# A change to a kernel

A Trainium2 kernel in raw Bass. Each change is traced through the code before it is run; then its result is given, and at the end why.

## The inputs

From the reference program:

~~~python
kernel_name = 'mk_sandwich_d1_jaxref_r8_877b7d'
~~~

The reference program's inputs, by name, type and shape:

~~~text
L0_attn_x: float32 [1, 2048, 128]
L0_attn_W0: float32 [128, 128]
L0_attn_Wkv: float32 [256, 128]
L0_attn_bkv: float32 [256]
L0_attn_eta: float32 []
L0_ffn_Wqkv: float32 [6, 128, 3072]
L0_ffn_q_scale: float32 [6, 64]
L0_ffn_k_scale: float32 [6, 64]
L0_ffn_Wo: float32 [6, 1024, 128]
L0_ffn_ln_g: float32 [6, 128]
L0_ffn_ln_b: float32 [6, 128]
L0_ffn_W1: float32 [6, 128, 682]
L0_ffn_b1: float32 [6, 682]
L0_ffn_W2: float32 [6, 341, 128]
L0_ffn_b2: float32 [6, 128]
~~~

## The kernel

This version passes the check below. Parts that the changes do not touch are left out, as marked.

~~~python
from contextlib import ExitStack
import concourse.bass as bass
from concourse import mybir
F32 = mybir.dt.float32
BF16 = mybir.dt.bfloat16
I32 = mybir.dt.int32
ALU = mybir.AluOpType
ACT = mybir.ActivationFunctionType
AX = mybir.AxisListType
P = 128
TOKENS = 2048
TILES = TOKENS // P
LAYERS = 6
QUAD = 4
GROUPS = TILES // QUAD
STEPS = LAYERS * TILES
LASTG = (LAYERS - 1) * GROUPS
ALLG = LAYERS * GROUPS
HEADS, HD, WIN = 16, 64, 32
NWIN = P // WIN
KEYS = 2 * WIN
PAIRS = HEADS // 2
HID = 341
HBLK = [(0, 128), (128, 128), (256, HID - 256)]
EPS = 1e-5
QK_SCALE = 8.0
LEVELS = 7
SEED = float(0x5F3759DF)
RA, RB, RC, RD, R4 = 0.4517456106905988, 1.5027395617164994, 2.121015328620893, 0.7667312148036857, 0.2740586127947685
ROUNDS = LEVELS - 1
BLK = P // 2
UNITS = [(0, 2), (2, 2), (4, 4), (8, 4), (12, 4)]
R_A = 4
WHOLE_P = []
WHOLE_H = []
NRING = 4
LOAD_M = 15
LOAD_W = 8
def group_at(s, lag):
    n = s - lag
    return n // QUAD if n >= 0 and n % QUAD == 0 and n // QUAD < ALLG else -1
def chunk_at(s, j):
    return QUAD * (s + 1) + j if 0 <= s < GROUPS - 1 else -1
def unit_at(s, lag):
    u = s - lag + 2
    return u if 1 <= u < len(UNITS) else -1
def build(nc, x_d, wvT_d, w0T_d, bv_d, eta_d, wqk_d, scale_d, mvT_d, wo_d, w1_d, w2_d, par_d,
          ident_d, rep_d, mask_d, rope_d, kfac_d, level_d, out_d):
    ctx = ExitStack()
    with ctx:
        def sb(name, shape, dt=F32):
            return ctx.enter_context(nc.sbuf_tensor(name, shape, dt))
        def sem(name):
            return ctx.enter_context(nc.semaphore(name))
        ident = sb("ident", [P, P])
        rep16 = sb("rep16", [P, P], BF16)
        mask16 = sb("mask16", [P, 2, 512], BF16)
        rope = sb("rope", [P, TILES, 4 * HD])
        kfac = sb("kfac", [P, 1])
        qk_scales = sb("qk_scales", [P, LAYERS, 4 * HD])
        wqk = sb("wqk", [P, 2, 2 * HEADS * HD])
        neg_half = sb("neg_half", [P, QUAD])
        eps = sb("eps", [P, QUAD])
# ... lines 64 to 67 left out
        x1 = sb("x1", [P, 2, 1 + TILES, HD])
# ... lines 69 to 74 left out
        par = sb("par", [P, LAYERS, 8])
# ... lines 76 to 92 left out
        xf = sb("xf", [P, 2, QUAD, HD])
        xh = sb("xh", [P, 512])
        xnT = xh
# ... lines 96 to 113 left out
        def quads(t):
            return t.rearrange("p (g k n) -> p g k n", k=QUAD, n=P)
# ... lines 116 to 134 left out
        def c_u(c):
            return x0S[:, c * P + 1:c * P + 1 + P]
        psq = ctx.enter_context(nc.psum_tensor("psq", [P, 1024], F32))
        pss = ctx.enter_context(nc.psum_tensor("pss", [P, 1024], F32))
        ring = [ctx.enter_context(nc.psum_tensor(f"ring{i}", [P, 512], F32)) for i in range(NRING)]
        blocks = [t[:, 512 * i:512 * i + 512].rearrange("p (o k n) -> p o k n", o=2, k=QUAD) for t in (psq, pss) for i in range(2)]
        rblock = [t[:, 0:256].rearrange("p (k n) -> p k n", k=QUAD) for t in ring]
        BOTH = [slice(0, BLK), slice(BLK, P)]
        LO, HI = BOTH
# ... lines 144 to 158 left out
        filled = [sem(f"filled{b}") for b in range(NRING)]
        freed = [sem(f"freed{b}") for b in range(NRING)]
        pk_done, pq_done = sem("pk_done"), sem("pq_done")
        rope_k, rope_q, sum_k, sum_q = sem("rope_k"), sem("rope_q"), sem("sum_k"), sem("sum_q")
        sq_k, sq_q, ss_k, ss_q = sem("sq_k"), sem("sq_q"), sem("ss_k"), sem("ss_q")
        ssc_ready, seed_ready, rg_ready, rb_ready, rs_ready, rf_ready, rp_ready, rn_ready, qn_k, qn_q = (
            sem(n) for n in ("ssc_ready", "seed_ready", "rg_ready", "rb_ready", "rs_ready", "rf_ready", "rp_ready",
                             "rn_ready", "qn_k", "qn_q"))
        pt_ready = sem("pt_ready")
        tab_ready, kprev_ready = sem("tab_ready"), sem("kprev_ready")
        s_ready, mx_ready, p_shifted, exp_done = sem("s_ready"), sem("mx_ready"), sem("p_shifted"), sem("exp_done")
        den_ready, rden_ready, p_ready = sem("den_ready"), sem("rden_ready"), sem("p_ready")
        xf_ready = sem("xf_ready")
        bst_ready, mv_ready, vare_ready, rstd_ready = sem("bst_ready"), sem("mv_ready"), sem("vare_ready"), sem("rstd_ready")
        xh_ready, mrs_ready, nmr_ready = sem("xh_ready"), sem("mrs_ready"), sem("nmr_ready")
        f_stats, f_var, f_rstd, f_norm, f_out, s_out = (
            sem(n) for n in ("f_stats", "f_var", "f_rstd", "f_norm", "f_out", "s_out"))
        NCONST, NTABLES = 3, 6
        def wait(eng, s, value):
            if isinstance(value, int) and value <= 0:
                return
            eng.wait_ge(s, value)
        ring_uses = [0]
        place = {}
        def take(what, n):
            use = ring_uses[0]
            ring_uses[0] = use + 1
            place[what, n] = use % NRING, use // NRING
            return place[what, n]
        block = ctx.enter_context(nc.Block())
        @block.tensor
        def _(pe):
            mm, tr = nc.tensor.matmul, nc.tensor.transpose
            wait(pe, s_const, 16 * NCONST)
            def project(t, n):
                tile, l = t % TILES, t // TILES
                if n in WHOLE_P:
                    return mm(psq[:, 512 * (n % 2):512 * (n % 2) + 512], x0S[:, tile * P:tile * P + P],
                              wqk[:, l % 2, 512 * n:512 * n + 512], start=True, stop=True)
                for w in range(NWIN):
                    last = mm(psq[WIN * w:WIN * w + WIN, 512 * (n % 2):512 * (n % 2) + 512],
                              x0S[:, tile * P + WIN * w:tile * P + WIN * w + WIN],
                              wqk[:, l % 2, 512 * n:512 * n + 512], start=True, stop=True)
                return last
            def halves_turned(banks, src, blocks=8):
                for blk in range(blocks):
                    for r in range(2):
                        rows = slice(64 * r, 64 * r + 64)
                        last = tr(banks[r][:, 64 * blk:64 * blk + 64], src(blk)[rows], ident[rows, rows])
                        if blk == blocks - 1:
                            last.then_inc(filled[ring.index(banks[r])], 1)
            def turn(banks, t, first):
                halves_turned(banks, lambda blk: qa[:, t % 2, (first + blk) * P:(first + blk) * P + P])
            def values(bank, t, w):
                tile, l = t % TILES, t // TILES
                for g in range(4):
                    last = mm(bank[WIN * g:WIN * g + WIN, :], x0S[:, tile * P + WIN * w:tile * P + WIN * w + WIN],
                              mh[:, l % 2, g, :, :].rearrange("p j n -> p (j n)"), start=True, stop=True)
                return last
            def mask(t):
                for g in range(4):
                    for r in range(2):
                        rows = slice(HD * r, HD * r + HD)
                        mm(pss[WIN * g:WIN * g + WIN, 512 * r:512 * r + 512], rep16[rows, WIN * g:WIN * g + WIN],
                           mask16[rows, int(t % TILES == 0), :], start=True, stop=False)
            def scores(t, half):
                for w in range(NWIN):
                    for g in range(4):
                        for r in range(2):
                            rows, pair = slice(HD * r, HD * r + HD), 4 * half + g
                            col = 512 * r + 256 * half + KEYS * w
                            last = mm(pss[WIN * g:WIN * g + WIN, col:col + KEYS], qT[rows, pair, WIN * w:WIN * w + WIN],
                                      kT[rows, t % 2, pair, WIN * w:WIN * w + KEYS],
                                      start=False, stop=(half == 1 and w == NWIN - 1))
                return last
            def mix(bank, t, part):
                for b in (2 * part, 2 * part + 1):
                    for half in range(2):
                        for w in range(NWIN):
                            slot, v_w = (t % 2, w - 1 + half) if w + half > 0 else ((t + 1) % 2, NWIN - 1)
                            last = mm(bank[WIN * w:WIN * w + WIN, 0:P],
                                      pT[:, half, b * P + WIN * w:b * P + WIN * w + WIN],
                                      u4[:, slot, v_w, b * P:b * P + P],
                                      start=(b == 0 and half == 0), stop=(b == 3 and half == 1))
                return last
            def hidden(bank, k, gate):
                h0, n = HBLK[k]
                col = h0 + gate * HID
                if (k, gate) in WHOLE_H:
                    return mm(bank[0:n, :], w1[:, col:col + n], xnT[:, :], start=True, stop=True)
                for c in range(0, n, WIN):
                    m = min(WIN, n - c)
                    last = mm(bank[c:c + m, :], w1[:, col + c:col + c + m], xnT[:, :], start=True, stop=True)
                return last
            def narrow(bank):
                for k in range(QUAD):
                    for j, (h0, n) in enumerate(HBLK):
                        n += j == 2
                        for w in range(NWIN):
                            rows = slice(WIN * w, WIN * w + WIN)
                            last = mm(bank[rows, k * P:k * P + P], uT[0:n, j, k * P + WIN * w:k * P + WIN * w + WIN],
                                      w2[0:n, j, :], start=(j == 0), stop=(j == 2))
                return last
            def merge(what, l):
                banks = [take("H%d" % j, l) for j in what]
                for bank, n in banks:
                    wait(pe, freed[bank], n)
                for k in range(4):
                    for j, (bank, n) in zip(what, banks):
                        rows = slice(HD * (j % 2), HD * (j % 2) + HD)
                        pair = 4 * (j // 2) + k
                        last = mm(ring[bank][:, k * P:k * P + P], mvT[rows, pair, :], wo[rows, pair, :], start=True, stop=True)
                        if k == 3:
                            last.then_inc(filled[bank], 1)
            def turn_in(g):
                pe.wait_ge(a_xn, g + 1)
                for k in range(QUAD):
                    last = tr(rbank[g][:, k, :], c_xn[:, g, k, :], ident[:, :])
                last.then_inc(a_tr, 1)
            def gram(g):
                pe.wait_ge(a_xT, g + 1)
                for k in range(QUAD):
                    for o in range(2):
                        for p in range(2):
                            last = mm(blocks[g][BOTH[p], o, k, :], c_xT[:, g, k, BOTH[p]], c_xT[:, g, k, BOTH[p ^ o]],
                                      start=True, stop=True)
                last.then_inc(a_gram, 1)
# ... lines 286 to 314 left out
            def targets(g):
                wait(pe, s_const, 16 * NCONST)
                for k in range(QUAD):
                    last = mm(rbank[g][:, k, :], c_xT[:, g, k, :], wvT, start=True, stop=True)
                last.then_inc(a_V, 1)
            def apply_x(g):
                bank, n = take("pT", g)
                pe.wait_ge(a_m, 4 * ROUNDS - 4 + g + 1)
                wait(pe, freed[bank], n)
                for k in range(QUAD):
                    last = mm(rbank[bank][:, k, :], c_xn[:, g, k, :], c_inv[:, g, k, :], start=True, stop=True)
                last.then_inc(filled[bank], 1)
            def apply_v(g):
                bank, n = take("qp", g)
                wait(pe, freed[bank], n)
                for k in range(QUAD):
                    last = mm(rbank[bank][:, k, :], c_inv[:, g, k, :], x0T[:, QUAD * g + k, :], start=True, stop=True)
                last.then_inc(filled[bank], 1)
            def chain_w(c):
                bank, n = take("cw", c)
                if c % QUAD == 0:
                    pbank, m = place["pT", c // QUAD]
                    pe.wait_ge(freed[pbank], m + 1)
                if c > 0:
                    dbank, m = place["cd", c - 1]
                    pe.wait_ge(freed[dbank], m + 1)
                wait(pe, freed[bank], n)
                mm(ring[bank][:, 0:P], c_pT[c // QUAD][:, c % QUAD, :], wT[:, :], start=True, stop=True).then_inc(filled[bank], 1)
            def chain_d(c):
                bank, n = take("cd", c)
                wbank, m = place["cw", c]
                pe.wait_ge(freed[wbank], m + 1)
                wait(pe, freed[bank], n)
                mm(ring[bank][:, 0:P], c_xn[:, c // QUAD, c % QUAD, :], c_u(c), start=True, stop=True).then_inc(filled[bank], 1)
            def features(u):
                bank, n = take("C", u)
                t0, size = UNITS[u]
                pe.wait_ge(l_done[1], u + 1)
                wait(pe, freed[bank], n)
                for k in range(size):
                    last = tr(ring[bank][:, k * P:k * P + P], x0T[:, t0 + k, :], ident[:, :])
                last.then_inc(filled[bank], 1)
# ... lines 357 to 407 left out
            for s in range(STEPS + 20):
                if chunk_at(s - 1, 1) >= 0:
                    chain_w(chunk_at(s - 1, 1))
                i = group_at(s, 14)
                if i >= 0:
                    bank, n = take("G2", i)
                    wait(pe, freed[bank], n)
                    hidden(ring[bank], 2, 1).then_inc(filled[bank], 1)
                t = s - 5
                if 0 <= t < STEPS:
                    bank, n = take("U3", t)
                    wait(pe, freed[bank], n)
                    values(ring[bank], t, 3).then_inc(filled[bank], 1)
# ... lines 421 to 441 left out
                    pe.wait_ge(sq_k, t + 1)
                    project(t, 0)
                    project(t, 1).then_inc(pq_done, 1)
                i = group_at(s, 14)
                if i >= 0:
                    bank, n = take("A1", i)
                    wait(pe, freed[bank], n)
                    hidden(ring[bank], 1, 0).then_inc(filled[bank], 1)
                i = group_at(s, 12)
                if i >= 0:
                    banks = [take("F0", i), take("F1", i)]
                    pe.wait_ge(xh_ready, i + 1)
                    for bank, n in banks:
# ... lines 455 to 457 left out
                if 0 <= t < STEPS:
                    bank, n = take("Y", t)
                    wait(pe, freed[bank], n)
                    pe.wait_ge(pt_ready, t + 1)
                    ubank, m = place["U3", t]
                    pe.wait_ge(freed[ubank], m + 1)
                    mix(ring[bank], t, 0)
                i = group_at(s, 13)
                if i >= 0:
                    bank, n = take("G0", i)
                    for r in range(2):
                        nbank, m = place["F%d" % r, i]
# ... lines 470 to 482 left out
                if 0 <= t < STEPS:
                    bank, n = place["Y", t]
                    mix(ring[bank], t, 1).then_inc(filled[bank], 1)
                i = group_at(s, 13)
                if i >= 0:
                    bank, n = take("A0", i)
                    wait(pe, freed[bank], n)
                    hidden(ring[bank], 0, 0).then_inc(filled[bank], 1)
                t = s - 3
                if 0 <= t < STEPS:
                    bank, n = take("U0", t)
                    if t % TILES == 0:
                        for j in range(QUAD):
# ... lines 496 to 498 left out
                    values(ring[bank], t, 0).then_inc(filled[bank], 1)
                if chunk_at(s - 1, 3) >= 0:
                    chain_d(chunk_at(s - 1, 3))
                i = group_at(s, 15)
                if i >= 0:
                    bank, n = take("Z", i)
                    if i % GROUPS == 0:
                        pe.wait_ge(w2_ready, 32 * (i // GROUPS + 1))
                    abank, m = place["A2", i]
                    pe.wait_ge(freed[abank], m + 1)
                    wait(pe, freed[bank], n)
                    narrow(ring[bank]).then_inc(filled[bank], 1)
                i = group_at(s, 14)
                if i >= 0:
                    bank, n = take("A2", i)
                    wait(pe, freed[bank], n)
                    hidden(ring[bank], 2, 0).then_inc(filled[bank], 1)
                t = s - 3
                if 0 <= t < STEPS:
                    bank, n = take("U1", t)
                    wait(pe, freed[bank], n)
                    values(ring[bank], t, 1).then_inc(filled[bank], 1)
# ... lines 521 to 526 left out
                        if j == 0:
                            pe.wait_ge(mw_ready, 32 * (l + 1))
                        merge((j, j + 1), l)
                i = group_at(s, 13)
                if i >= 0:
                    bank, n = take("G1", i)
                    wait(pe, freed[bank], n)
                    hidden(ring[bank], 1, 1).then_inc(filled[bank], 1)
# ... lines 535 to 578 left out
        def _(dve):
            v = nc.vector
            v.memset(neg_half[:, :], -0.5)
            v.memset(eps[:, :], EPS)
            v.memset(x1[:, :, 0, :], 0.0)
            v.memset(ss[:, :, 1], 1e-24)
            v.memset(x0S[:, 0:1], 0.0)
            v.memset(uT[:, 2, :], 1.0)
            v.memset(rcon[:, 0:1], -RA)
            v.memset(rcon[:, 1:2], -RC)
            v.memset(coef[:, :], 0.0).then_inc(s_cv, 1)
            for g in range(GROUPS):
# ... lines 591 to 632 left out
            def chain_u(c):
                bank, n = place["cw", c]
                if c % QUAD == 0:
                    qbank, m = place["qp", c // QUAD]
                    dve.wait_ge(freed[qbank], m + 1)
                dve.wait_ge(filled[bank], n + 1)
                v.tensor_tensor(c_u(c), ring[bank][:, 0:P], c_u(c), ALU.subtract).then_inc(freed[bank], 1)
            def chain_W(c):
                bank, n = place["cd", c]
                dve.wait_ge(filled[bank], n + 1)
                v.scalar_tensor_tensor(wT[:, :], ring[bank][:, 0:P], coef[:, 1:2], wT[:, :], ALU.mult,
                                       ALU.add).then_inc(freed[bank], 1)
            def result(u):
                t0, size = UNITS[u]
                bank, n = place["cd", t0 + size - 1]
                dve.wait_ge(freed[bank], n + 1)
                rows = x0T[:, t0:t0 + size, :]
                v.tensor_tensor(rows, rows, x0S[:, t0 * P + 1:t0 * P + 1 + size * P].rearrange("p (k n) -> p k n", n=P),
                                ALU.add).then_inc(l_y, 1)
                dve.wait_ge(l_y, u + 1)
                for k in range(size):
                    last = v.bn_stats(lbst[:, k, :], x0T[:, t0 + k, :])
                last.then_inc(l_bst[0], 1)
                dve.wait_ge(l_bst[0], u + 1)
                wait(dve, l_nmr[0], u)
                for k in range(size):
                    last = v.bn_aggr(lmv[:, 0, k, :], lbst[:, k, :])
                last.then_inc(l_mv[0], 1)
# ... lines 661 to 692 left out
            for s in range(STEPS + 20):
# ... lines 694 to 704 left out
                if 0 <= t < STEPS:
# ... lines 706 to 709 left out
                        dve.wait_ge(filled[bank], n + 1)
                    v.tensor_tensor(a3[t % 2][:, 0:16, :], q3,
                                    tab[:, t % 2, 0, :].unsqueeze(1).broadcast_to([P, HEADS, HD]), ALU.mult)
                i = group_at(s, 14)
                if i >= 0:
                    bank, n = place["A1", i]
                    dve.wait_ge(filled[bank], n + 1)
                    gbank, m = place["G1", i]
                    dve.wait_ge(freed[gbank], m + 1)
                    rows = HBLK[1][1]
                    v.scalar_tensor_tensor(uT[0:rows, 1, :], ring[bank][0:rows, :], par[0:rows, i // GROUPS, 3:4],
                                           uT[0:rows, 1, :], ALU.add, ALU.mult).then_inc(freed[bank], 1)
                if chunk_at(s - 1, 2) >= 0:
                    chain_W(chunk_at(s - 1, 2))
                t = s - 1
                if 0 <= t < STEPS:
                    wait(dve, sum_q, t)
                    v.tensor_tensor(b4[:, 0:16], q4[:, :, ::-1, :],
                                    tab[:, t % 2, 1, :].rearrange("p (a d) -> p a d", a=2).unsqueeze(1)
                                    .broadcast_to([P, HEADS, 2, HD // 2]), ALU.mult).then_inc(rope_q, 1)
                t = s - 5
                if 0 <= t < STEPS:
# ... lines 732 to 749 left out
                if 0 <= t < STEPS:
                    dve.wait_ge(sq_k, t + 1)
                    wait(dve, ssc_ready, t)
                    v.tensor_reduce(ss[:, 16:32, 0], sq[:, 1, :].rearrange("p (h d) -> p h d", d=HD),
                                    AX.X, ALU.add).then_inc(ss_k, 1)
                i = group_at(s, 13)
                if i >= 0:
                    bank, n = place["A0", i]
                    dve.wait_ge(filled[bank], n + 1)
                    gbank, m = place["G0", i]
                    dve.wait_ge(freed[gbank], m + 1)
                    rows = HBLK[0][1]
                    v.scalar_tensor_tensor(uT[0:rows, 0, :], ring[bank][0:rows, :], par[0:rows, i // GROUPS, 2:3],
                                           uT[0:rows, 0, :], ALU.add, ALU.mult).then_inc(freed[bank], 1)
                i = group_at(s, 17)
                if i >= LASTG:
                    g = i - LASTG
                    zbank, m = place["Z", i]
# ... lines 768 to 774 left out
                    last.then_inc(f_stats, 1)
                i = group_at(s, 9)
                if i >= 0:
                    dve.wait_ge(xf_ready, 48 * (i + 1))
                    wait(dve, mv_ready, i)
                    for k in range(QUAD):
                        last = v.bn_stats(bst[:, k, :], xf[:, :, k, :])
                    last.then_inc(bst_ready, 1)
                if chunk_at(s - 1, 3) >= 0:
                    chain_W(chunk_at(s - 1, 3))
                i = group_at(s, 14)
                if i >= 0:
                    bank, n = place["A2", i]
                    dve.wait_ge(filled[bank], n + 1)
                    gbank, m = place["G2", i]
                    dve.wait_ge(freed[gbank], m + 1)
                    rows = HBLK[2][1]
                    v.scalar_tensor_tensor(uT[0:rows, 2, :], ring[bank][0:rows, :], par[0:rows, i // GROUPS, 4:5],
                                           uT[0:rows, 2, :], ALU.add, ALU.mult).then_inc(freed[bank], 1)
                u = unit_at(s, 1)
                if u >= 2:
                    result(u)
                i = group_at(s, 19)
                if i >= LASTG:
                    g = i - LASTG
                    dve.wait_ge(f_rstd, g + 1)
# ... lines 801 to 806 left out
                    v.tensor_tensor(part, x0T[:, QUAD * g:QUAD * g + QUAD, :], part, ALU.add).then_inc(f_out, 1)
                if chunk_at(s, 0) >= 0:
                    chain_u(chunk_at(s, 0))
                i = group_at(s, 15)
                if i >= 0:
                    bank, n = place["Z", i]
                    dve.wait_ge(filled[bank], n + 1)
                    g = i % GROUPS
                    v.tensor_tensor(x0T[:, QUAD * g:QUAD * g + QUAD, :].rearrange("p k (a n) -> p k a n", a=2),
                                    ring[bank][:, :].rearrange("p (k a n) -> p k a n", k=QUAD, a=2),
                                    x1[:, :, 1 + QUAD * g:1 + QUAD * g + QUAD, :].rearrange("p a k n -> p k a n"), ALU.add).then_inc(freed[bank], 1)
                t = s - 1
                if 0 <= t < STEPS:
# ... lines 820 to 844 left out
                if 0 <= t < STEPS:
                    wait(dve, sum_k, t)
                    v.tensor_tensor(b4[:, 16:32], q4[:, :, ::-1, :],
                                    tab[:, t % 2, 3, :].rearrange("p (a d) -> p a d", a=2).unsqueeze(1)
                                    .broadcast_to([P, HEADS, 2, HD // 2]), ALU.mult).then_inc(rope_k, 1)
                t = s - 1
                if 0 <= t < STEPS:
# ... lines 852 to 870 left out
        def _(act):
            cp = nc.scalar.copy
            wait(act, s_cv, 1)
            def normal(g):
                act.wait_ge(a_rs, R_A * (g + 1))
                for k in range(QUAD):
                    t = QUAD * g + k
                    last = nc.scalar.activation(c_xn[:, g, k, :], xmid[:, t, :], ACT.Identity, bias=anmr[:, t:t + 1],
                                                scale=arstd[:, t:t + 1])
                last.then_inc(a_xn, 1)
            def turned(g):
                act.wait_ge(a_tr, g + 1)
                cp(c_xT[:, g], rbank[g]).then_inc(a_xT, 1)
            def grammed(g):
                act.wait_ge(s_cv, 3)
                act.wait_ge(a_gram, g + 1)
                nc.scalar.activation(c_g[:, g], blocks[g], ACT.Copy, scale=coef[:, 0:1]).then_inc(a_g, 1)
            def merged(j):
                bank, n = place["H%d" % j, 0]
                act.wait_ge(filled[bank], n + 1)
                cp(mh[:, 0, :, 2 * (j % 2) + j // 2, :],
                   ring[bank][:, :].rearrange("p (k n) -> p k n", k=4)).then_inc(freed[bank], 1)
            def layer_norm(u, j):
                t0, size = UNITS[u]
                act.wait_ge(l_nmr[j], u + 1)
                for k in range(size):
                    last = nc.scalar.activation(x0T[:, t0 + k, :], (x0T, xmid)[j][:, t0 + k, :], ACT.Identity,
                                                bias=lnmr[:, j, k:k + 1], scale=lrstd[:, j, k:k + 1])
                last.then_inc(l_done[j], 1)
            def featured(u):
                t0, size = UNITS[u]
                bank, n = place["C", u]
                act.wait_ge(filled[bank], n + 1)
                cp(x0S[0:64, t0 * P:(t0 + size) * P], ring[bank][0:64, 0:size * P])
                cp(x0S[64:P, t0 * P + 1:(t0 + size) * P + 1], ring[bank][64:P, 0:size * P]).then_inc(freed[bank], 1)
# ... lines 906 to 945 left out
            for s in range(STEPS + 20):
# ... lines 947 to 955 left out
                if 0 <= t < STEPS:
# ... lines 957 to 965 left out
                    wait(act, kprev_ready, t)
                    nc.scalar.copy(kT[:, t % 2, :, WIN + 64:WIN + 128],
                                   ring[bank][:, :].rearrange("p (k n) -> p k n", k=PAIRS)).then_inc(freed[bank], 1)
                i = group_at(s, 13)
                if i >= 0:
                    bank, n = place["G2", i]
                    act.wait_ge(filled[bank], n + 1)
# ... lines 973 to 976 left out
                    nc.scalar.activation(uT[0:rows, 2, :], ring[bank][0:rows, :], ACT.Gelu,
                                         bias=par[0:rows, i // GROUPS, 7:8]).then_inc(freed[bank], 1)
                t = s - 4
                if 0 <= t < STEPS:
                    bank, n = place["U3", t]
                    act.wait_ge(filled[bank], n + 1)
                    if t >= 1:
                        ybank, m = place["Y", t - 1]
                        act.wait_ge(filled[ybank], m + 1)
                    nc.scalar.copy(u4[:, t % 2, 3, :], ring[bank][:, :]).then_inc(freed[bank], 1)
                u = unit_at(s, 1)
                if u >= 0:
# ... lines 989 to 995 left out
                if 0 <= t < STEPS:
                    act.wait_ge(ssc_ready, t + 1)
                    wait(act, rn_ready, t)
                    nc.scalar.activation(rg[:, :].bitcast(I32), ssc[:, :].bitcast(I32), ACT.Copy, bias=SEED,
                                         scale=-0.5).then_inc(seed_ready, 1)
                    act.wait_ge(seed_ready, t + 1)
                    wait(act, rb_ready, t)
                    nc.scalar.activation(ra[:, :], rg[:, :], ACT.Square).then_inc(rg_ready, 1)
                t = s - 3
                if 0 <= t < STEPS:
                    bank, n = place["U2", t]
                    act.wait_ge(filled[bank], n + 1)
                    if t >= 2:
                        ybank, m = place["Y", t - 2]
                        act.wait_ge(filled[ybank], m + 1)
                    nc.scalar.copy(u4[:, t % 2, 2, :], ring[bank][:, :]).then_inc(freed[bank], 1)
                t = s - 2
                if 0 <= t < STEPS:
# ... lines 1014 to 1024 left out
                if 0 <= t < STEPS:
                    act.wait_ge(rb_ready, t + 1)
                    nc.scalar.activation(rs1[:, :], rb[:, :], ACT.Square, bias=rcon[:, 0:1]).then_inc(rs_ready, 1)
                    nc.scalar.activation(rs2[:, :], rb[:, :], ACT.Square, bias=rcon[:, 1:2]).then_inc(rs_ready, 1)
                    wait(act, rp_ready, t)
                    act.wait_ge(rs_ready, 2 * t + 1)
                    nc.scalar.activation(rf1[:, :], rs1[:, :], ACT.Copy, bias=RB)
                    act.wait_ge(rs_ready, 2 * t + 2)
                    nc.scalar.activation(rf2[:, :], rs2[:, :], ACT.Copy, bias=R4 * RD, scale=R4).then_inc(rf_ready, 1)
                i = group_at(s, 11)
                if i >= 0:
                    for r in (1, 0) if 0 == 0 else (1,):
                        bank, n = place["F%d" % r, i]
                        act.wait_ge(filled[bank], n + 1)
                    l = i // GROUPS
                    nc.scalar.activation(xnT[:, :].rearrange("p (k r n) -> p k r n", k=QUAD, r=2)[:, :, 0, :],
                                         ring[bank][:, 0:QUAD * 64].rearrange("p (k n) -> p k n", k=QUAD), ACT.Identity, bias=par[:, l, 1:2],
                                         scale=par[:, l, 0:1]).then_inc(freed[bank], 1)
                t = s - 3
                if 0 <= t < STEPS:
                    act.wait_ge(p_shifted, t + 1)
                    nc.scalar.activation(pr[:, t % 2, :], pr[:, t % 2, :], ACT.Exp, scale=QK_SCALE).then_inc(exp_done, 1)
                i = group_at(s, 12)
                if i >= 0:
                    bank, n = place["G0", i]
                    act.wait_ge(filled[bank], n + 1)
# ... lines 1051 to 1053 left out
                    rows = HBLK[0][1]
                    nc.scalar.activation(uT[0:rows, 0, :], ring[bank][0:rows, :], ACT.Gelu,
                                         bias=par[0:rows, i // GROUPS, 5:6]).then_inc(freed[bank], 1)
                i = group_at(s, 11)
                if i >= 0:
                    for r in (1, 0) if 1 == 0 else (1,):
                        bank, n = place["F%d" % r, i]
                        act.wait_ge(filled[bank], n + 1)
                    l = i // GROUPS
                    nc.scalar.activation(xnT[:, :].rearrange("p (k r n) -> p k r n", k=QUAD, r=2)[:, :, 1, :],
                                         ring[bank][:, 0:QUAD * 64].rearrange("p (k n) -> p k n", k=QUAD), ACT.Identity, bias=par[:, l, 1:2],
                                         scale=par[:, l, 0:1]).then_inc(freed[bank], 1)
                t = s - 0
                if 0 <= t < STEPS:
# ... lines 1068 to 1071 left out
                if 0 <= t < STEPS:
                    bank, n = place["U0", t]
                    act.wait_ge(filled[bank], n + 1)
                    if t >= 2:
                        ybank, m = place["Y", t - 2]
                        act.wait_ge(filled[ybank], m + 1)
                    nc.scalar.copy(u4[:, t % 2, 0, :], ring[bank][:, :]).then_inc(freed[bank], 1)
                u = unit_at(s, 2)
                if u >= 0:
                    featured(u)
                t = s - 2
                if 0 <= t < STEPS:
                    bank, n = place["U1", t]
                    act.wait_ge(filled[bank], n + 1)
                    if t >= 2:
                        ybank, m = place["Y", t - 2]
                        act.wait_ge(filled[ybank], m + 1)
                    nc.scalar.copy(u4[:, t % 2, 1, :], ring[bank][:, :]).then_inc(freed[bank], 1)
                i = group_at(s, 9)
                if i >= 0:
                    act.wait_ge(nmr_ready, i + 1)
                    if i > 0:
                        abank, m = place["A2", i - 1]
                        act.wait_ge(filled[abank], m + 1)
                    for k in range(QUAD):
                        last = nc.scalar.activation(xh[:, k * P:k * P + P].rearrange("p (a n) -> p a n", a=2), xf[:, :, k, :],
                                                    ACT.Identity, bias=nmr[:, k:k + 1], scale=rstd[:, k:k + 1])
                    last.then_inc(xh_ready, 1)
                i = group_at(s, 12)
                if i >= 0:
                    bank, n = place["G1", i]
                    act.wait_ge(filled[bank], n + 1)
# ... lines 1104 to 1107 left out
                    nc.scalar.activation(uT[0:rows, 1, :], ring[bank][0:rows, :], ACT.Gelu,
                                         bias=par[0:rows, i // GROUPS, 6:7]).then_inc(freed[bank], 1)
                u = unit_at(s, 1)
                if u >= 0:
                    layer_norm(u, 1)
                t = s - 1
                if 0 <= t < STEPS:
# ... lines 1115 to 1118 left out
                    nc.scalar.activation(kT[:, t % 2, :, 0:WIN], kT[:, (t + 1) % 2, :, P:P + WIN],
                                         ACT.Copy, scale=kfac[:, 0:1]).then_inc(kprev_ready, 1)
                i = group_at(s, 14)
                if 0 <= i < LASTG:
# ... lines 1123 to 1137 left out
        def _(pool):
# ... lines 1139 to 1141 left out
            def roots(mean_var, n, t_var, t_rstd, t_mrs, t_nmr, step, base):
                mean, var = (mean_var[:, :, k:k + 1].rearrange("p k o -> p (k o)") for k in range(2))
                g_.tensor_tensor(t_var, var, eps[:, 0:n], ALU.add).then_inc(step, 1)
                pool.wait_ge(step, base + 1)
                g_.tensor_tensor(t_rstd, t_var, neg_half[:, 0:n], ALU.pow).then_inc(step, 1)
                pool.wait_ge(step, base + 2)
                g_.tensor_tensor(t_mrs, mean, t_rstd, ALU.mult).then_inc(step, 1)
                pool.wait_ge(step, base + 3)
                return g_.tensor_scalar(t_nmr, t_mrs, -1.0, None, ALU.mult)
            def layer_norm(u, j):
                size = UNITS[u][1]
                pool.wait_ge(l_mv[j], u + 1)
                wait(pool, l_done[j], u)
                roots(lmv[:, j, 0:size, :], size, lvare[:, j, 0:size], lrstd[:, j, 0:size], lmrs[:, j, 0:size],
                      lnmr[:, j, 0:size], l_rs[j], 3 * u).then_inc(l_nmr[j], 1)
# ... lines 1157 to 1179 left out
            for s in range(0, STEPS + 20):
# ... lines 1181 to 1205 left out
                if 0 <= t < STEPS:
                    pool.wait_ge(rn_ready, t + 1)
                    pool.wait_ge(sum_k, t + 1)
                    g_.tensor_tensor(a3[t % 2][:, 16:32, :], a3[t % 2][:, 16:32, :],
                                     rn[:, 16:32].unsqueeze(2).broadcast_to([P, HEADS, HD]), ALU.mult).then_inc(qn_k, 1)
                i = group_at(s, 20)
                if i >= LASTG:
# ... lines 1213 to 1221 left out
                if 0 <= t < STEPS:
                    pool.wait_ge(rn_ready, t + 1)
                    pool.wait_ge(sum_q, t + 1)
                    g_.tensor_tensor(a3[t % 2][:, 0:16, :], a3[t % 2][:, 0:16, :],
                                     rn[:, 0:16].unsqueeze(2).broadcast_to([P, HEADS, HD]), ALU.mult).then_inc(qn_q, 1)
                t = s - 5
                if 0 <= t < STEPS:
# ... lines 1229 to 1249 left out
        def _(sp):
            x_v = x_d.rearrange("(t p) d -> p t d", p=P)
            def load_x(g):
                sp.dma_start(xmid[:, QUAD * g:QUAD * g + QUAD, :], x_v[:, QUAD * g:QUAD * g + QUAD, :]).then_inc(a_x[g], 16)
            load_x(0)
            sp.dma_start(ident[:, :], ident_d).then_inc(s_ident, 16)
            load_x(1)
            sp.dma_start(eta_bc[:, :], eta_d.partition_broadcast(P)).then_inc(s_level, 16)
# ... lines 1258 to 1266 left out
            def load_m(l):
                sp.dma_start(mvT[:, :, :], mvT_d[l]).then_inc(mw_ready, 16)
                sp.dma_start(wo[:, :, :], wo_d[l].rearrange("(a p) n -> p a n", p=P)).then_inc(mw_ready, 16)
            def load_w1(l):
                sp.dma_start(w1[:, :], w1_d[l]).then_inc(w1_ready, 16)
            def load_w2(l):
                sp.dma_start(w2[:, 0:2, :], w2_d[l, 0:256, :].rearrange("(a p) n -> p a n", p=P)).then_inc(w2_ready, 16)
                sp.dma_start(w2[0:HID + 1 - 256, 2, :], w2_d[l, 256:HID + 1, :]).then_inc(w2_ready, 16)
# ... lines 1275 to 1280 left out
            out_v = out_d.rearrange("(t p) d -> p t d", p=P)
            for s in range(STEPS + 20):
                i = group_at(s, 8)
                if i >= 0:
                    g = i % GROUPS
                    bank, n = place["Y", QUAD * i + QUAD - 1]
                    sp.wait_ge(freed[bank], n + 1)
                    wait(sp, xh_ready, i)
                    tiles = slice(1 + QUAD * g, 1 + QUAD * g + QUAD)
                    sp.dma_start(xf[:, 0], x1[:, 0, tiles, :]).then_inc(xf_ready, 16)
                    sp.dma_start(xf[1:P, 1], x1[0:P - 1, 1, tiles, :]).then_inc(xf_ready, 16)
                    sp.dma_start(xf[0:1, 1], x1[P - 1:P, 1, QUAD * g:QUAD * g + QUAD, :]).then_inc(xf_ready, 16)
                l = s // TILES
                if s == GROUPS:
# ... lines 1295 to 1317 left out
def constants():
    import numpy as np
    ident = np.eye(P, dtype=np.float32)
# ... lines 1321 to 1333 left out
    scale = base[None, :] ** power
# ... lines 1335 to 1341 left out
    kfac = np.tile(np.concatenate([base, base]) ** (P // (WIN // 2)), 2).astype(np.float32)[:, None]
# ... lines 1343 to 1351 left out
def kernel(L0_attn_x, L0_attn_W0, L0_attn_Wkv, L0_attn_bkv, L0_attn_eta, L0_ffn_Wqkv, L0_ffn_q_scale,
# ... lines 1353 to 1356 left out
    ident, rep, mask, rope, kfac, level = constants()
# ... lines 1358 to 1361 left out
    par = np.zeros((LAYERS, P, 8), np.float32)
# ... lines 1363 to 1383 left out
    ins = [nc.dram_tensor(f"in_{n}", a.shape, F32, kind="ExternalInput").ap() for n, a in arrays.items()]
    out = nc.dram_tensor("out", (TOKENS, P), F32, kind="ExternalOutput").ap()
# ... lines 1386 to 1389 left out
~~~

## The check

Each version is built for the chip and then run in the instruction-level simulator with its race detector on. The run must end, and the outputs must be finite and agree with the reference within bounds. A version can fail by a data race, a semaphore race, a deadlock, NaN or inf, wrong values, a read of memory that it has not written, or a refusal by the build. The simulator fills memory that was never written with NaN and refuses most reads of bytes that still belong to an earlier tile. The race detector takes semaphore waits and drains, with what follows from them, as order. Queue order serves between TensorE's matmuls and transposes, except in the row-tile case below; on another engine it does not order a compute instruction's write after an earlier compute instruction's read, whatever the distance. It also counts as data races, when nothing orders them, two engines on one PSUM bank and 32-partition quadrant, reads included; two matmuls from different row tiles of one tiling mode into one bank and quadrant; and two Pool instructions in which different Q7 cores both read or both write the same 16 partitions, the cores being counted from each operand's start partition. A wait on an engine's compute instruction covers its earlier compute instructions. Most reads of SBUF or PSUM bytes last written under another tensor's name are refused, padding included.

## Change 1, to the kernel above

~~~diff
--- before.py
+++ after.py
@@ -39,6 +39,12 @@
 def group_at(s, lag):
     n = s - lag
     return n // QUAD if n >= 0 and n % QUAD == 0 and n // QUAD < ALLG else -1
+def feed_at(s, lag, cut):
+    for i in (ALLG - 2, ALLG - 1):
+        if s == QUAD * i + lag - cut:
+            return i
+    i = group_at(s, lag)
+    return i if i < ALLG - 2 else -1
 def chunk_at(s, j):
     return QUAD * (s + 1) + j if 0 <= s < GROUPS - 1 else -1
 def unit_at(s, lag):
@@ -52,7 +58,8 @@
             return ctx.enter_context(nc.sbuf_tensor(name, shape, dt))
         def sem(name):
             return ctx.enter_context(nc.semaphore(name))
-        ident = sb("ident", [P, P])
+        ident_pad = sb("ident_pad", [P, 2 * P])
+        ident = ident_pad[:, 1:1 + P]
         rep16 = sb("rep16", [P, P], BF16)
         mask16 = sb("mask16", [P, 2, 512], BF16)
         rope = sb("rope", [P, TILES, 4 * HD])
@@ -168,7 +175,7 @@
         tab_ready, kprev_ready = sem("tab_ready"), sem("kprev_ready")
         s_ready, mx_ready, p_shifted, exp_done = sem("s_ready"), sem("mx_ready"), sem("p_shifted"), sem("exp_done")
         den_ready, rden_ready, p_ready = sem("den_ready"), sem("rden_ready"), sem("p_ready")
-        xf_ready = sem("xf_ready")
+        xf_ready, last_ready = sem("xf_ready"), sem("last_ready")
         bst_ready, mv_ready, vare_ready, rstd_ready = sem("bst_ready"), sem("mv_ready"), sem("vare_ready"), sem("rstd_ready")
         xh_ready, mrs_ready, nmr_ready = sem("xh_ready"), sem("mrs_ready"), sem("nmr_ready")
         f_stats, f_var, f_rstd, f_norm, f_out, s_out = (
@@ -408,7 +415,7 @@
             for s in range(STEPS + 20):
                 if chunk_at(s - 1, 1) >= 0:
                     chain_w(chunk_at(s - 1, 1))
-                i = group_at(s, 14)
+                i = feed_at(s, 14, 2)
                 if i >= 0:
                     bank, n = take("G2", i)
                     wait(pe, freed[bank], n)
@@ -442,12 +449,12 @@
                     pe.wait_ge(sq_k, t + 1)
                     project(t, 0)
                     project(t, 1).then_inc(pq_done, 1)
-                i = group_at(s, 14)
+                i = feed_at(s, 14, 2)
                 if i >= 0:
                     bank, n = take("A1", i)
                     wait(pe, freed[bank], n)
                     hidden(ring[bank], 1, 0).then_inc(filled[bank], 1)
-                i = group_at(s, 12)
+                i = feed_at(s, 12, 1)
                 if i >= 0:
                     banks = [take("F0", i), take("F1", i)]
                     pe.wait_ge(xh_ready, i + 1)
@@ -462,7 +469,7 @@
                     ubank, m = place["U3", t]
                     pe.wait_ge(freed[ubank], m + 1)
                     mix(ring[bank], t, 0)
-                i = group_at(s, 13)
+                i = feed_at(s, 13, 2)
                 if i >= 0:
                     bank, n = take("G0", i)
                     for r in range(2):
@@ -483,7 +490,17 @@
                 if 0 <= t < STEPS:
                     bank, n = place["Y", t]
                     mix(ring[bank], t, 1).then_inc(filled[bank], 1)
-                i = group_at(s, 13)
+                if s == STEPS + 4:
+                    bank, n = take("XS", ALLG - 1)
+                    ybank, m = place["Y", STEPS - 1]
+                    pe.wait_ge(freed[ybank], m + 1)
+                    wait(pe, freed[bank], n)
+                    first = 1 + TILES - QUAD
+                    mm(ring[bank][:, 0:QUAD * HD], ident_pad[:, 0:P],
+                       x1[:, 1, first:first + QUAD, :].rearrange("p k n -> p (k n)"), start=True, stop=False)
+                    mm(ring[bank][:, 0:QUAD * HD], ident_pad[:, P:2 * P],
+                       x1[:, 1, first - 1:first - 1 + QUAD, :].rearrange("p k n -> p (k n)"), start=False, stop=True).then_inc(filled[bank], 1)
+                i = feed_at(s, 13, 2)
                 if i >= 0:
                     bank, n = take("A0", i)
                     wait(pe, freed[bank], n)
@@ -499,7 +516,7 @@
                     values(ring[bank], t, 0).then_inc(filled[bank], 1)
                 if chunk_at(s - 1, 3) >= 0:
                     chain_d(chunk_at(s - 1, 3))
-                i = group_at(s, 15)
+                i = feed_at(s, 15, 2)
                 if i >= 0:
                     bank, n = take("Z", i)
                     if i % GROUPS == 0:
@@ -508,7 +525,7 @@
                     pe.wait_ge(freed[abank], m + 1)
                     wait(pe, freed[bank], n)
                     narrow(ring[bank]).then_inc(filled[bank], 1)
-                i = group_at(s, 14)
+                i = feed_at(s, 14, 2)
                 if i >= 0:
                     bank, n = take("A2", i)
                     wait(pe, freed[bank], n)
@@ -527,7 +544,7 @@
                         if j == 0:
                             pe.wait_ge(mw_ready, 32 * (l + 1))
                         merge((j, j + 1), l)
-                i = group_at(s, 13)
+                i = feed_at(s, 13, 2)
                 if i >= 0:
                     bank, n = take("G1", i)
                     wait(pe, freed[bank], n)
@@ -584,6 +601,8 @@
             v.memset(ss[:, :, 1], 1e-24)
             v.memset(x0S[:, 0:1], 0.0)
             v.memset(uT[:, 2, :], 1.0)
+            v.memset(ident_pad[:, 0:1], 0.0)
+            v.memset(ident_pad[:, 1 + P:2 * P], 0.0)
             v.memset(rcon[:, 0:1], -RA)
             v.memset(rcon[:, 1:2], -RC)
             v.memset(coef[:, :], 0.0).then_inc(s_cv, 1)
@@ -710,7 +729,7 @@
                         dve.wait_ge(filled[bank], n + 1)
                     v.tensor_tensor(a3[t % 2][:, 0:16, :], q3,
                                     tab[:, t % 2, 0, :].unsqueeze(1).broadcast_to([P, HEADS, HD]), ALU.mult)
-                i = group_at(s, 14)
+                i = feed_at(s, 14, 2)
                 if i >= 0:
                     bank, n = place["A1", i]
                     dve.wait_ge(filled[bank], n + 1)
@@ -752,7 +771,7 @@
                     wait(dve, ssc_ready, t)
                     v.tensor_reduce(ss[:, 16:32, 0], sq[:, 1, :].rearrange("p (h d) -> p h d", d=HD),
                                     AX.X, ALU.add).then_inc(ss_k, 1)
-                i = group_at(s, 13)
+                i = feed_at(s, 13, 2)
                 if i >= 0:
                     bank, n = place["A0", i]
                     dve.wait_ge(filled[bank], n + 1)
@@ -761,7 +780,7 @@
                     rows = HBLK[0][1]
                     v.scalar_tensor_tensor(uT[0:rows, 0, :], ring[bank][0:rows, :], par[0:rows, i // GROUPS, 2:3],
                                            uT[0:rows, 0, :], ALU.add, ALU.mult).then_inc(freed[bank], 1)
-                i = group_at(s, 17)
+                i = group_at(s, 16)
                 if i >= LASTG:
                     g = i - LASTG
                     zbank, m = place["Z", i]
@@ -775,14 +794,17 @@
                     last.then_inc(f_stats, 1)
                 i = group_at(s, 9)
                 if i >= 0:
-                    dve.wait_ge(xf_ready, 48 * (i + 1))
+                    if i < ALLG - 1:
+                        dve.wait_ge(xf_ready, 48 * (i + 1))
+                    else:
+                        dve.wait_ge(last_ready, 2)
                     wait(dve, mv_ready, i)
                     for k in range(QUAD):
                         last = v.bn_stats(bst[:, k, :], xf[:, :, k, :])
                     last.then_inc(bst_ready, 1)
                 if chunk_at(s - 1, 3) >= 0:
                     chain_W(chunk_at(s - 1, 3))
-                i = group_at(s, 14)
+                i = feed_at(s, 14, 2)
                 if i >= 0:
                     bank, n = place["A2", i]
                     dve.wait_ge(filled[bank], n + 1)
@@ -794,7 +816,7 @@
                 u = unit_at(s, 1)
                 if u >= 2:
                     result(u)
-                i = group_at(s, 19)
+                i = group_at(s, 20)
                 if i >= LASTG:
                     g = i - LASTG
                     dve.wait_ge(f_rstd, g + 1)
@@ -807,7 +829,7 @@
                     v.tensor_tensor(part, x0T[:, QUAD * g:QUAD * g + QUAD, :], part, ALU.add).then_inc(f_out, 1)
                 if chunk_at(s, 0) >= 0:
                     chain_u(chunk_at(s, 0))
-                i = group_at(s, 15)
+                i = feed_at(s, 15, 2)
                 if i >= 0:
                     bank, n = place["Z", i]
                     dve.wait_ge(filled[bank], n + 1)
@@ -966,7 +988,7 @@
                     wait(act, kprev_ready, t)
                     nc.scalar.copy(kT[:, t % 2, :, WIN + 64:WIN + 128],
                                    ring[bank][:, :].rearrange("p (k n) -> p k n", k=PAIRS)).then_inc(freed[bank], 1)
-                i = group_at(s, 13)
+                i = feed_at(s, 13, 2)
                 if i >= 0:
                     bank, n = place["G2", i]
                     act.wait_ge(filled[bank], n + 1)
@@ -1031,20 +1053,23 @@
                     nc.scalar.activation(rf1[:, :], rs1[:, :], ACT.Copy, bias=RB)
                     act.wait_ge(rs_ready, 2 * t + 2)
                     nc.scalar.activation(rf2[:, :], rs2[:, :], ACT.Copy, bias=R4 * RD, scale=R4).then_inc(rf_ready, 1)
-                i = group_at(s, 11)
-                if i >= 0:
-                    for r in (1, 0) if 0 == 0 else (1,):
+                i = feed_at(s, 11, 1)
+                if i >= 0:
+                    l = i // GROUPS
+                    for r in (0, 1) if i >= ALLG - 2 else (0,):
                         bank, n = place["F%d" % r, i]
                         act.wait_ge(filled[bank], n + 1)
-                    l = i // GROUPS
-                    nc.scalar.activation(xnT[:, :].rearrange("p (k r n) -> p k r n", k=QUAD, r=2)[:, :, 0, :],
-                                         ring[bank][:, 0:QUAD * 64].rearrange("p (k n) -> p k n", k=QUAD), ACT.Identity, bias=par[:, l, 1:2],
-                                         scale=par[:, l, 0:1]).then_inc(freed[bank], 1)
+                        if r == 0:
+                            other, m = place["F1", i]
+                            act.wait_ge(filled[other], m + 1)
+                        nc.scalar.activation(xnT[:, :].rearrange("p (k r n) -> p k r n", k=QUAD, r=2)[:, :, r, :],
+                                             ring[bank][:, 0:QUAD * 64].rearrange("p (k n) -> p k n", k=QUAD), ACT.Identity,
+                                             bias=par[:, l, 1:2], scale=par[:, l, 0:1]).then_inc(freed[bank], 1)
                 t = s - 3
                 if 0 <= t < STEPS:
                     act.wait_ge(p_shifted, t + 1)
                     nc.scalar.activation(pr[:, t % 2, :], pr[:, t % 2, :], ACT.Exp, scale=QK_SCALE).then_inc(exp_done, 1)
-                i = group_at(s, 12)
+                i = feed_at(s, 12, 2)
                 if i >= 0:
                     bank, n = place["G0", i]
                     act.wait_ge(filled[bank], n + 1)
@@ -1054,11 +1079,10 @@
                     rows = HBLK[0][1]
                     nc.scalar.activation(uT[0:rows, 0, :], ring[bank][0:rows, :], ACT.Gelu,
                                          bias=par[0:rows, i // GROUPS, 5:6]).then_inc(freed[bank], 1)
-                i = group_at(s, 11)
-                if i >= 0:
-                    for r in (1, 0) if 1 == 0 else (1,):
-                        bank, n = place["F%d" % r, i]
-                        act.wait_ge(filled[bank], n + 1)
+                i = feed_at(s, 11, 1)
+                if 0 <= i < ALLG - 2:
+                    bank, n = place["F1", i]
+                    act.wait_ge(filled[bank], n + 1)
                     l = i // GROUPS
                     nc.scalar.activation(xnT[:, :].rearrange("p (k r n) -> p k r n", k=QUAD, r=2)[:, :, 1, :],
                                          ring[bank][:, 0:QUAD * 64].rearrange("p (k n) -> p k n", k=QUAD), ACT.Identity, bias=par[:, l, 1:2],
@@ -1087,6 +1111,14 @@
                         ybank, m = place["Y", t - 2]
                         act.wait_ge(filled[ybank], m + 1)
                     nc.scalar.copy(u4[:, t % 2, 1, :], ring[bank][:, :]).then_inc(freed[bank], 1)
+                if s == STEPS + 4:
+                    bank, n = place["XS", ALLG - 1]
+                    ybank, m = place["Y", STEPS - 1]
+                    first = 1 + TILES - QUAD
+                    act.wait_ge(freed[ybank], m + 1)
+                    nc.scalar.copy(xf[:, 0], x1[:, 0, first:first + QUAD, :]).then_inc(last_ready, 1)
+                    act.wait_ge(filled[bank], n + 1)
+                    nc.scalar.copy(xf[:, 1], ring[bank][:, 0:QUAD * HD].rearrange("p (k n) -> p k n", k=QUAD)).then_inc(last_ready, 1)
                 i = group_at(s, 9)
                 if i >= 0:
                     act.wait_ge(nmr_ready, i + 1)
@@ -1097,7 +1129,7 @@
                         last = nc.scalar.activation(xh[:, k * P:k * P + P].rearrange("p (a n) -> p a n", a=2), xf[:, :, k, :],
                                                     ACT.Identity, bias=nmr[:, k:k + 1], scale=rstd[:, k:k + 1])
                     last.then_inc(xh_ready, 1)
-                i = group_at(s, 12)
+                i = feed_at(s, 12, 2)
                 if i >= 0:
                     bank, n = place["G1", i]
                     act.wait_ge(filled[bank], n + 1)
@@ -1281,7 +1313,7 @@
             out_v = out_d.rearrange("(t p) d -> p t d", p=P)
             for s in range(STEPS + 20):
                 i = group_at(s, 8)
-                if i >= 0:
+                if 0 <= i < ALLG - 1:
                     g = i % GROUPS
                     bank, n = place["Y", QUAD * i + QUAD - 1]
                     sp.wait_ge(freed[bank], n + 1)
~~~

### Trace

1. The hunks in order.
 - `feed_at` is new: it returns 22 or 23 at `s == QUAD * i + lag - cut`, and otherwise the `group_at` value if below 22.
 - `ident` becomes a view of `ident_pad` [128, 256], columns 1 to 128.
 - `last_ready` is a new semaphore.
 - PE: lags for G2, A1, F, G0, A0, Z, A2 and G1 go through `feed_at`. New use `XS` of a ring bank at s = 100 with two fp32 matmuls.
 - DVE: two memsets of `ident_pad`; `feed_at` for A1, A0, A2 and Z; final lags 17 to 16 and 19 to 20; `bn_stats` of the last group waits on `last_ready` 2.
 - ACT: `feed_at` for G2, F, G0 and G1; the F halves are rewritten; at s = 100 two copies fill `xf` for the last group.
 - SP: the last group's three `xf` DMAs go away.

2. `feed_at` by hand. STEPS = 96, ALLG = 24. For PE lag 14, cut 2: group 21 comes at 84 + 14 = 98, group 22 at 88 + 12 = 100, group 23 at 92 + 12 = 104. For F (12, 1): 21 at 96, 22 at 99, 23 at 103. For (13, 2): 97, 99, 103. For Z (15, 2): 99, 101, 105. No group is skipped or repeated, because `return i if i < ALLG - 2 else -1` drops the old slots of 22 and 23.

3. Is the shift matrix right? `ident_pad[:, 0:P]` has column 0 zero and column m equal to identity column m-1, so output row m is row m-1 of `x1[:, 1, 13:17]`, and row 0 is zero. `ident_pad[:, P:2 * P]` has pad column 128, which is identity column 127, as its column 0, and zeros after, so output row 0 adds row 127 of `x1[:, 1, 12:16]`. The removed DMAs used `x1[0:P - 1, 1, tiles]` with tiles 13:17 and `x1[P - 1:P, 1, 12:16]`. The values agree.

4. Who writes all of `ident_pad`? Column 0 and columns 129 to 255 come from `v.memset(ident_pad[:, 0:1], 0.0)` and `v.memset(ident_pad[:, 1 + P:2 * P], 0.0)`; columns 1 to 128 come from the DMA. The three do not overlap. The memsets precede the `s_cv` increment on DVE, and PE at s = 100 has waited on much later DVE work. The 4-byte start offset is legal, since the Trainium skill's SBUF page asks only for a multiple of the element size. The added 512 bytes per partition is small.

5. Are the new matmuls legal in PSUM? Output is [128, 256] fp32, 1 KiB, in one bank. The first has `start=True, stop=False`, the second `start=False, stop=True`, back to back with the same row tile and the same columns. They accumulate as the Trainium skill's PSUM page states. `wait(pe, freed[bank], n)` precedes them, so the former reader of the bank is finished.

6. Does ACT overwrite `xf` while group 22 is still being read? ACT's own reads of `xf` for 22 occur at its s = 97 and end in `xh_ready`. PE waits `xh_ready` before F(22), and ACT waits `filled` of both F banks at its s = 98 (feed_at(98, 11, 1) = 22). That orders the reads before the copies at s = 100. DVE's `bn_stats` for 22 lies behind `nmr_ready`, which ACT waited on at s = 97. The write is ordered.

7. Is `x1` complete at that point? `act.wait_ge(freed[ybank], m + 1)` and the same wait on PE name Y of tile 95, the last one. The evacuation of Y is left out, but SP's old code relied on the same wait for the fourth tile of a group. DVE waits `last_ready` 2, and the two increments are on successive ACT copies, so both must have completed.

8. F halves. For 22 and 23 the loop writes r = 0 then r = 1 into `xnT`, which is `xh`. Before r = 0 it waits `filled` of F0 and F1, so all turns have read `xh`. Each half frees its own bank by `.then_inc(freed[bank], 1)`. For groups below 22 the r = 1 half stays in the second block. Every F bank is freed once.

9. Does the earlier pull of group 22 block before s = 100? PE takes at s = 99, in order: U3(94), U2(95), F0, F1(22), Y(94), G0(22), A0(22), Z(21), G1(22). Z(21) reuses F1's bank and A0 reuses F0's; ACT frees both at its s = 98 before its G0(22), which sits later in that step. G1 reuses Y(94)'s bank. At s = 100: G2(22), U3(95), A1(22), Y(95), XS, A2(22). XS reuses G2(22)'s bank, freed by ACT's Gelu at its s = 99, ahead of the s = 100 copies. No cycle shows in the printed lines; the waits at ACT's G0 and G2 are partly left out.

10. Ring accounting for XS. A use with index n on a bank waits `freed[bank]` to reach n, so every use must increment `freed` once. The PE side increments `filled[bank]`. The only reader is
 `nc.scalar.copy(xf[:, 1], ring[bank][:, 0:QUAD * HD]...).then_inc(last_ready, 1)`.
 It increments `last_ready`, not `freed[bank]`. Does anything else free it? `place["XS", ...]` is read only in that ACT block; the name is new, so no unchanged line can name it. The `xf[:, 0]` copy also increments `last_ready`. `freed` of that bank therefore stays one short.

11. Is the bank used again after XS? Call XS use k, with n = k // 4. Later takes: A2(22) at s = 100 is k+1; Z(22) at s = 101 is k+2; at s = 103 F0(23) is k+3, F1(23) k+4, G0(23) k+5, A0(23) k+6, G1(23) k+7; at s = 104 G2(23) is k+8. F1(23) returns to XS's bank and should wait `freed[bank]` ≥ n + 1, while only uses 0 to n-1 have incremented it, giving n. The body of `for bank, n in banks:` is left out, so that wait is not certain from print.

12. The printed case settles it. G2(23), k+8, is on the same bank with index n + 2, and its wait is visible: `bank, n = take("G2", i)` then `wait(pe, freed[bank], n)`. It needs n + 2; the increments available are n from before XS and at most one from F1(23), so at most n + 1. No later use can add one, since PE issues in program order and stands at this wait.

13. The rest follows. ACT waits for `filled` of the group 23 uses, DVE waits for A1, A2 and Z of 23, and the last output group is never stored. The stop does not depend on timing.

14. Weighing. The shift, the memsets, the `xf` ordering, the F rewrite and the schedule up to s = 100 all close. The certain fault is the missing `freed` increment for XS: PE is expected to stop at s = 103 in F1(23), or at the latest at G2(23) at s = 104. No race or bad value is found ahead of it, so the run should end in a hang.

Verdict before the run: it deadlocks (chance of passing: 3 in 100).

### Result

The version deadlocked.

~~~text
DeadlockException: Deadlock detected!
simulate(): machine quiescent with 25 timeline(s) still parked — deadlock:
  core 0 I-21400: parked on SemWait { wait: SyncWait { sync_type: semaphore, id: 152, ant_name: Some("freed2"), wait_mode: sem_ge_imm, wait_value: Some(295), wait_reg: None }, receive_overhead_ns: 29 }
  core 0 I-26106: parked on SemWait { wait: SyncWait { sync_type: semaphore, id: 146, ant_name: Some("filled0"), wait_mode: sem_ge_imm, wait_value: Some(297), wait_reg: None }, receive_overhead_ns: 11 }
  core 0 I-31855: parked on SemWait { wait: SyncWait { sync_type: semaphore, id: 147, ant_name: Some("filled1"), wait_mode: sem_ge_imm, wait_value: Some(296), wait_reg: None }, receive_overhead_ns: 4 }
  core 0 I-34404: parked on SemWait { wait: SyncWait { sync_type: semaphore, id: 193, ant_name: Some("f_stats"), wait_mode: sem_ge_imm, wait_value: Some(6), wait_reg: None }, receive_overhead_ns: 35 }
[cut]
~~~

## Trying a fix

Steps 10 to 12 found it: the `XS` reader never increments `freed[bank]`. The parked wait for `freed2` at 295 fits F1(23), four uses after `XS` on that bank. With `filled1` 296 and `filled0` 297, F0(23) and A0(23) are unfilled. The message is cut after `f_stats`.

~~~diff
--- before.py
+++ after.py
@@ -798,5 +798,7 @@
                         dve.wait_ge(xf_ready, 48 * (i + 1))
                     else:
-                        dve.wait_ge(last_ready, 2)
+                        bank, n = place["XS", ALLG - 1]
+                        dve.wait_ge(last_ready, 1)
+                        dve.wait_ge(freed[bank], n + 1)
                     wait(dve, mv_ready, i)
                     for k in range(QUAD):
@@ -1119,5 +1121,5 @@
                     nc.scalar.copy(xf[:, 0], x1[:, 0, first:first + QUAD, :]).then_inc(last_ready, 1)
                     act.wait_ge(filled[bank], n + 1)
-                    nc.scalar.copy(xf[:, 1], ring[bank][:, 0:QUAD * HD].rearrange("p (k n) -> p k n", k=QUAD)).then_inc(last_ready, 1)
+                    nc.scalar.copy(xf[:, 1], ring[bank][:, 0:QUAD * HD].rearrange("p (k n) -> p k n", k=QUAD)).then_inc(freed[bank], 1)
                 i = group_at(s, 9)
                 if i >= 0:
~~~

The second copy now frees the `XS` bank, so F1(23) and G2(23) get their counts. DVE waits for `last_ready` 1 and for that same free, so both halves of `xf` are complete. Later increments of that `freed` follow PE's wait for this one, so no semaphore race should arise. No space is added. The main risk is a fault in the final groups, which never ran, above all from the final lags 16 and 20 with their partly unprinted waits. Chance of passing: 82 in 100.

The patched version passed the check.

The pass confirms that the bank needed its missing free and bears out the remaining schedule in the simulator; the patched version was not run on a chip. It cures the fault and gives nothing up. The `last_ready` wait is redundant, since a wait on the second copy covers the first. The forecast's "the final groups, which never ran" is too wide: final statistics for groups 20 and 21 precede the likely stop at s = 103. The wait that keeps `freed` ordered at F1(23) is in left-out lines, but the parked wait for `freed2` at 295 fits it.

## Why change 1 failed

Ring use n of a bank waits until `freed[bank]` reaches n, so each use owes exactly one increment. The rule comes from `take` and the waits `wait(pe, freed[bank], n)`. Before the change, the printed ring readers gave that increment when they finished, and no `XS` use existed.

A chip would hang too: the Trainium skill's page on debugging hangs lists an unsatisfiable semaphore wait as a cause (not run).

The trace in hindsight. The verdict was right. Step 10 decided it, and step 11's count of takes holds. Step 13 leaves A0 out of DVE's waits: with PE stopped at F1, DVE most likely parks at A0 of group 23 and never reaches A1, A2 or Z.

Step 11 depended on the left-out body of `for bank, n in banks:`. The message fits F1's wait, so step 12's fallback at G2 was not needed. Step 7 rested on the left-out evacuation of Y, and step 9 on partly left-out ACT waits. The patched version keeps those lines and passes. No second fault showed.

To carry over. When a change adds a use of a counted buffer ring, check that exactly one increment of that slot's `freed` semaphore follows the new use's last read, and count takes forward to the next use of the same slot.
